# A change to a kernel

A Trainium2 kernel in Tile for eight cores. Each change is traced through the code before it is run; then its result is given, and at the end why.

## The inputs

From the reference program:

~~~python
kernel_name = 'mk_prb_d1_jaxref_r8_455eb1'
~~~

The reference program's inputs, by name, type and shape, before any split over the cores:

~~~text
L0_attn_hidden_states: bfloat16 [1, 1024, 512]
L0_attn_in_proj_w: bfloat16 [18560, 512]
L0_attn_conv_w: bfloat16 [10240, 1, 4]
L0_attn_conv_b: bfloat16 [10240]
L0_attn_dt_bias: bfloat16 [128]
L0_attn_A_log: bfloat16 [128]
L0_attn_D: bfloat16 [128]
L0_attn_norm_w: bfloat16 [8192]
L0_attn_out_proj_w: bfloat16 [512, 8192]
L0_ffn_c1_w: bfloat16 [16, 512]
L0_ffn_c2_w: bfloat16 [1792, 16]
L0_ffn_w1: bfloat16 [1792, 512]
L0_ffn_w2t: bfloat16 [1792, 512]
~~~

## The kernel

This version passes the check below.

~~~python
import concourse.bass as bass
import concourse.tile as tile
from concourse import mybir
from concourse.kernels.custom_comms.mesh import (
    tile_mesh_allgather_device,
    tile_mesh_reducescatter_device,
)
ALL8 = ("core_a", "core_b", "hbm")
BF = mybir.dt.bfloat16
F32 = mybir.dt.float32
ACT = mybir.ActivationFunctionType
ALU = mybir.AluOpType
AX = mybir.AxisListType
P = 128
HID = 512
T = 1024
NC_ = T // P
KK = HID // P
H = 16
HD = 64
DIN = 8192
GRP = 1024
INT = 224
PIECES = (2, 2, 2, 1, 1)
def input_shard_spec():
    return {
        "L0_attn_dt_bias": (ALL8,),
        "L0_attn_A_log": (ALL8,),
        "L0_attn_D": (ALL8,),
        "L0_attn_norm_w": (ALL8,),
        "L0_attn_out_proj_w": (None, ALL8),
        "L0_ffn_c2_w": (ALL8, None),
        "L0_ffn_w1": (ALL8, None),
        "L0_ffn_w2t": (ALL8, None),
    }
def kernel(tc, ins, outs):
    nc = tc.nc
    x_d = ins["L0_attn_hidden_states"]
    w_d = ins["L0_attn_in_proj_w"]
    cw_d = ins["L0_attn_conv_w"]
    cb_d = ins["L0_attn_conv_b"]
    out = outs[0]
    pid = nc.sync.partition_id()
    with (
        tc.sbuf_pool(name="const", bufs=1) as cst,
        tc.sbuf_pool(name="raw", bufs=1) as rawp,
        tc.sbuf_pool(name="work", bufs=2) as wk,
        tc.psum_pool(name="ps", bufs=2) as ps,
    ):
        def psA(shape, name, dt=F32):
            return ps.tile(shape, dt, name=name, tag="A", bufs=3)
        def psY(shape, name):
            return ps.tile(shape, F32, name=name, tag="Y", bufs=3)
        def psT(shape, name, dt=BF):
            return ps.tile(shape, dt, name=name, tag="T", bufs=2)
        def r2(shape, name):
            return rawp.tile(shape, BF, name=name, tag="r2", bufs=20)
        xin = []
        for g in range(4):
            t_ = wk.tile([P, 2, HID], BF, name="xin", tag="xin", bufs=4)
            nc.sync.dma_start(out=t_[:], in_=x_d[0, g * 2 * P:(g + 1) * 2 * P, :].rearrange("(c p) k -> p c k", p=P))
            xin.append(t_)
        pida = nc.scalar.partition_id()
        wdc = rawp.tile([32, HID], BF, name="wdc")
        nc.scalar.dma_start(out=wdc[0:16, :], in_=w_d[bass.ds(pida * H + (2 * DIN + 2048), H), :])
        nc.scalar.dma_start(out=wdc[16:32, :], in_=ins["L0_ffn_c1_w"][:, :])
        wb = rawp.tile([P, 2, HID], BF, name="wb")
        for i in range(2):
            nc.scalar.dma_start(out=wb[:, i, :], in_=w_d[bass.ds(pida * P + (2 * DIN + 1024 * i), P), :])
        wx = [r2([P, 2, HID], "wx") for _ in range(4)]
        wxsrc = w_d[bass.ds(pid * GRP + DIN, GRP), :].rearrange("(p q) k -> p q k", q=8)
        for i in range(4):
            nc.sync.dma_start(out=wx[i][:], in_=wxsrc[:, i * 2:(i + 1) * 2])
        cwx = cst.tile([P, 8, 4], BF, name="cwx")
        cwb = cst.tile([P, 2, 4], BF, name="cwb")
        cbb = cst.tile([P, 2], BF, name="cbb")
        cbx = cst.tile([P, 8], BF, name="cbx")
        onesf = cst.tile([P, P], F32, name="onesf")
        nc.gpsimd.memset(onesf[:], 1.0)
        onesb = cst.tile([P, P], BF, name="onesb")
        nc.vector.memset(onesb[:], 1.0)
        def tri(name, cmp, base, pat, mult, src, dt_):
            f = cst.tile([P, P], dt_, name=name)
            nc.gpsimd.affine_select(out=f[:], in_=src[:], compare_op=cmp, fill=0.0,
                                    base=base, pattern=[[pat, P]], channel_multiplier=mult)
            return f
        ident = tri("identb", ALU.is_equal, 0, -1, 1, onesb, BF)
        alog = cst.tile([P, H], BF, name="alog")
        dtb = cst.tile([P, H], BF, name="dtb")
        dD = cst.tile([P, H], BF, name="dD")
        dDf = cst.tile([P, H], F32, name="dDf")
        for t_, nm in ((dtb, "L0_attn_dt_bias"), (alog, "L0_attn_A_log"), (dD, "L0_attn_D")):
            nc.gpsimd.dma_start(out=t_[:], in_=ins[nm][:].unsqueeze(0).broadcast_to([P, H]))
        nc.gpsimd.tensor_copy(out=dDf[:], in_=dD[:])
        le_f = tri("lef", ALU.is_ge, 0, 1, -1, onesf, F32)
        le_b = tri("leb", ALU.is_ge, 0, 1, -1, onesb, BF)
        gt_f = tri("gtf", ALU.is_gt, 0, -1, 1, onesf, F32)
        gt_b = tri("gtb", ALU.is_gt, 0, -1, 1, onesb, BF)
        mhalf = cst.tile([P, 2], F32, name="mhalf")
        nc.gpsimd.memset(mhalf[:, 0:1], -0.5)
        nc.gpsimd.memset(mhalf[:, 1:2], 0.5)
        eps = cst.tile([P, 1], F32, name="eps")
        nc.vector.memset(eps[:], 1e-5)
        nc.scalar.preload_act_table_set("natural_log_exp_and_others")
        leE = cst.tile([P, P, H], BF, name="leE")
        nc.gpsimd.tensor_copy(out=leE[:], in_=le_b[:].unsqueeze(2).broadcast_to([P, P, H]))
        wg = [r2([P, 2, HID], "wg") for _ in range(4)]
        wgsrc = w_d[bass.ds(pid * GRP, GRP), :].rearrange("(p q) k -> p q k", q=8)
        for i in range(4):
            nc.sync.dma_start(out=wg[i][:], in_=wgsrc[:, i * 2:(i + 1) * 2])
        nc.sync.dma_start(
            out=cwx[:],
            in_=cw_d[bass.ds(pid * GRP, GRP), 0, :].rearrange("(p q) k -> p q k", q=8),
        )
        nc.sync.dma_start(out=cbx[:], in_=cb_d[bass.ds(pid * GRP, GRP)].rearrange("(p q) -> p q", q=8))
        for i in range(2):
            nc.sync.dma_start(out=cwb[:, i, :], in_=cw_d[bass.ds(pid * P + (DIN + 1024 * i), P), 0, :])
            nc.sync.dma_start(out=cbb[:, i:i + 1], in_=cb_d[bass.ds(pid * P + (DIN + 1024 * i), P)].unsqueeze(1))
        w1 = rawp.tile([112, 2, HID], BF, name="w1")
        nc.sync.dma_start(out=w1[:], in_=ins["L0_ffn_w1"].rearrange("(q p) k -> p q k", q=2))
        c2 = rawp.tile([112, 2, 2, 16], BF, name="c2")
        for i in range(2):
            nc.sync.dma_start(out=c2[:, :, i, :], in_=ins["L0_ffn_c2_w"].rearrange("(q p) k -> p q k", q=2))
        w2 = cst.tile([112, 2, HID], BF, name="w2")
        nc.sync.dma_start(out=w2[:], in_=ins["L0_ffn_w2t"].rearrange("(q p) k -> p q k", q=2))
        wo = [r2([P, GRP], "wo") for _ in range(4)]
        for mb in range(4):
            nc.sync.dma_start(out=wo[mb][:], in_=ins["L0_attn_out_proj_w"][mb * P:(mb + 1) * P, :])
        nw = cst.tile([P, 8], BF, name="nw")
        for dl in range(8):
            nc.sync.dma_start(
                out=nw[dl * 16:(dl + 1) * 16, :],
                in_=ins["L0_attn_norm_w"].rearrange("(h dl q) -> dl h q", h=16, dl=8)[dl],
            )
        def cp(eng, out, in_):
            if eng is nc.scalar:
                nc.scalar.copy(out=out, in_=in_)
            else:
                eng.tensor_copy(out=out, in_=in_)
        def transpose_group(srcs, dst, width=P, eng=None, rows=P):
            n = len(srcs)
            pt = psT([P, n, width], "ptr")
            for i, s in enumerate(srcs):
                nc.tensor.transpose(pt[0:rows, i, :], s, ident[0:s.shape[0], 0:s.shape[0]])
            cp(eng or nc.vector, dst, pt[0:rows])
        xnT = cst.tile([P, KK, T], BF, name="xnT")
        def layernorm(g):
            mv = wk.tile([P, 4, 2], F32, name="mv")
            rs = wk.tile([P, 4], F32, name="rs")
            for j in range(4):
                c = g * 4 + j
                st = wk.tile([P, 6], F32, name="st")
                nc.vector.bn_stats(out=st[:], in_=xin[c // 2][:, c % 2, :])
                nc.vector.bn_aggr(out=mv[:, j, :], in_=st[:])
            nc.scalar.activation(out=rs[:], in_=mv[:, :, 1], func=ACT.Ln, bias=eps[:])
            nc.scalar.activation(out=rs[:], in_=rs[:], func=ACT.Exp, scale=-0.5)
            for j in range(4):
                c = g * 4 + j
                xn = xin[c // 2][:, c % 2, :]
                nc.vector.tensor_scalar(out=xn, in0=xn, scalar1=mv[:, j, 0:1],
                                        scalar2=rs[:, j:j + 1], op0=ALU.subtract, op1=ALU.mult)
                transpose_group([xn[:, k * P:(k + 1) * P] for k in range(KK)],
                                xnT[:, :, c * P:(c + 1) * P], eng=nc.scalar)
        wdcT = cst.tile([P, KK, 32], BF, name="wdcT")
        wbT = cst.tile([P, KK, 2, P], BF, name="wbT")
        wxT = [r2([P, KK, 2, P], "wxT") for _ in range(4)]
        layernorm(0)
        for i in range(2):
            transpose_group([wb[:, i, k * P:(k + 1) * P] for k in range(KK)], wbT[:, :, i, :], eng=nc.scalar)
        transpose_group([wdc[:, k * P:(k + 1) * P] for k in range(KK)], wdcT[:], width=32, eng=nc.scalar)
        layernorm(1)
        zp = psA([P, NC_, 32], "zp")
        for c in range(NC_):
            for k in range(KK):
                nc.tensor.matmul(zp[:, c, :], xnT[:, k, c * P:(c + 1) * P], wdcT[:, k, :],
                                 start=(k == 0), stop=(k == KK - 1))
        z = cst.tile([P, NC_, H], F32, name="z")
        nc.vector.tensor_tensor(out=z[:], in0=zp[:, :, 0:16], in1=dtb[:].unsqueeze(1).broadcast_to([P, NC_, H]),
                                op=ALU.add)
        za = cst.tile([P, NC_, H], F32, name="za")
        nc.vector.scalar_tensor_tensor(out=za[:], in0=z[:], scalar=-1.0, in1=z[:], op0=ALU.mult, op1=ALU.min)
        nc.scalar.activation(out=za[:], in_=za[:], func=ACT.Exp)
        nc.scalar.activation(out=za[:], in_=za[:], func=ACT.Ln, bias=1.0)
        dt = cst.tile([P, NC_, H], F32, name="dt")
        nc.vector.scalar_tensor_tensor(out=dt[:], in0=z[:], scalar=0.0, in1=za[:], op0=ALU.max, op1=ALU.add)
        Ab = cst.tile([P, H], F32, name="Ab")
        nc.scalar.activation(out=Ab[:], in_=alog[:], func=ACT.Exp)
        a = cst.tile([P, NC_, H], F32, name="a")
        nc.vector.scalar_tensor_tensor(out=a[:], in0=dt[:], scalar=-1.0,
                                       in1=Ab[:].unsqueeze(1).broadcast_to([P, NC_, H]),
                                       op0=ALU.mult, op1=ALU.mult)
        abf = cst.tile([P, NC_, H], BF, name="abf")
        nc.vector.tensor_copy(out=abf[:], in_=a[:])
        cums = psA([P, 3, NC_ * H], "cums")
        af = a[:].rearrange("p c h -> p (c h)")
        nc.tensor.matmul(cums[:, 0, :], le_f[:], af, start=True, stop=True)
        nc.tensor.matmul(cums[:, 1, :], gt_f[:], af, start=True, stop=True)
        nc.tensor.matmul(cums[:, 2, :], onesf[:], af, start=True, stop=True)
        edec = cst.tile([P, 3, NC_, H], F32, name="edec")
        nc.scalar.activation(out=edec[:].rearrange("p s c h -> p s (c h)"), in_=cums[:], func=ACT.Exp)
        for q in range(8):
            transpose_group([wx[q // 2][:, q % 2, k * P:(k + 1) * P] for k in range(KK)], wxT[q // 2][:, :, q % 2, :],
                            eng=(nc.vector if q % 2 else nc.scalar))
        PAD = 3
        bpre = cst.tile([P, 2, PAD + T], BF, name="bpre")
        nc.vector.memset(bpre[:, :, 0:PAD], 0.0)
        xpre = cst.tile([P, 8, 2, PAD + 512], BF, name="xpre")
        nc.vector.memset(xpre[:, :, 0, 0:PAD], 0.0)
        cwxf = cst.tile([P, 8, 4], F32, name="cwxf")
        cwbf = cst.tile([P, 2, 4], F32, name="cwbf")
        dgb = cst.tile([P, 2, 4, P], BF, name="dgb")
        BCT = cst.tile([P, 2, T], BF, name="BCT")
        Btok = cst.tile([P, NC_, P], BF, name="Btok")
        def proj1(dst, lhs, th, eng):
            pp = psA([P, 512], "pp")
            for k in range(KK):
                nc.tensor.matmul(pp[:], lhs(k), xnT[:, k, th * 512:(th + 1) * 512],
                                 start=(k == 0), stop=(k == KK - 1))
            cp(eng, dst, pp[:])
        def proj(th):
            t0 = th * 512
            for i in range(2):
                proj1(bpre[:, i, PAD + t0:PAD + t0 + 512], lambda k: wbT[:, k, i, :], th, nc.vector)
            for q in range(8):
                proj1(xpre[:, q, th, PAD:], lambda k: wxT[q // 2][:, k, q % 2, :], th,
                      nc.vector if th == 0 and q % 2 else nc.scalar)
                if th == 0:
                    nc.gpsimd.tensor_copy(out=xpre[:, q, 1, 0:PAD], in_=xpre[:, q, 0, 512:])
        proj(0)
        L = cst.tile([P, NC_, H, P], BF, name="L")
        Rs = {}
        def makeR(c, eng):
            R = wk.tile([P, P, H], BF, name="R", tag="r4", bufs=3)
            eng.tensor_tensor(out=R[:], in0=leE[:], in1=abf[:, c, :].unsqueeze(1).broadcast_to([P, P, H]),
                              op=ALU.mult)
            Rs[c] = R
        for c in range(NC_):
            makeR(c, nc.gpsimd if c in (2, 5, 7) else nc.vector)
            R = Rs[c]
            for b in range(4):
                df = psY([P, 32, H], "df")
                nc.tensor.matmul(df[:].rearrange("p i h -> p (i h)"), gt_b[:],
                                 R[:, b * 32:(b + 1) * 32, :].rearrange("p i h -> p (i h)"), start=True, stop=True)
                nc.scalar.activation(out=L[:, c, :, b * 32:(b + 1) * 32].rearrange("p h i -> p i h"),
                                     in_=df[:], func=ACT.Exp)
        dtbf = cst.tile([P, NC_, H], BF, name="dtbf")
        nc.vector.tensor_copy(out=dtbf[:], in_=dt[:])
        e_b = cst.tile([P, NC_, H], BF, name="e_b")
        nc.vector.tensor_copy(out=e_b[:], in_=edec[:, 0])
        wdec = cst.tile([P, NC_, H], BF, name="wdec")
        nc.vector.tensor_tensor(out=wdec[:], in0=edec[:, 1], in1=dt[:], op=ALU.mult)
        sdec = cst.tile([P, NC_, H], BF, name="sdec")
        nc.vector.tensor_copy(out=sdec[:], in_=edec[:, 2])
        uhl = cst.tile([P, NC_, 2, 16], BF, name="uhl")
        nc.vector.tensor_copy(out=uhl[:, :, 0, :], in_=zp[:, :, 16:32])
        nc.vector.tensor_tensor(out=uhl[:, :, 1, :], in0=zp[:, :, 16:32], in1=uhl[:, :, 0, :], op=ALU.subtract)
        nc.vector.tensor_copy(out=cwxf[:], in_=cwx[:])
        nc.vector.tensor_copy(out=cwbf[:], in_=cwb[:])
        for i in range(2):
            for k in range(4):
                nc.vector.tensor_scalar(out=dgb[:, i, k, :], in0=ident[:], scalar1=cwbf[:, i, k:k + 1],
                                        scalar2=None, op0=ALU.mult)
        def conv_bc(th):
            t0 = th * 512
            for i in range(2):
                pp = psA([P, 512], "pp")
                for k in range(4):
                    nc.tensor.matmul(pp[:], dgb[:, i, k, :], bpre[:, i, t0 + k:t0 + k + 512],
                                     start=(k == 0), stop=(k == 3))
                nc.scalar.activation(out=BCT[:, i, t0:t0 + 512], in_=pp[:], func=ACT.Silu, bias=cbb[:, i:i + 1])
            transpose_group([BCT[:, 0, t0 + c * P:t0 + (c + 1) * P] for c in range(4)],
                            Btok[:, th * 4:(th + 1) * 4, :], eng=nc.scalar)
        def conv_x(th):
            for q in range(8):
                ta = wk.tile([P, 2, 512], BF, name="ta", tag="xin", bufs=4)
                tb = wk.tile([P, 2, 512], BF, name="tb", tag="xin", bufs=4)
                for k in range(4):
                    nc.vector.tensor_scalar(out=(ta if k < 2 else tb)[:, k % 2, :], in0=xpre[:, q, th, k:k + 512],
                                            scalar1=cwxf[:, q, k:k + 1], scalar2=None, op0=ALU.mult)
                nc.vector.tensor_tensor(out=ta[:], in0=ta[:], in1=tb[:], op=ALU.add)
                nc.gpsimd.tensor_tensor(out=xpre[:, q, th, PAD:], in0=ta[:, 0, :], in1=ta[:, 1, :], op=ALU.add)
        def conv_silu(th):
            for q in range(8):
                nc.scalar.activation(out=xpre[:, q, th, PAD:], in_=xpre[:, q, th, PAD:], func=ACT.Silu,
                                     bias=cbx[:, q:q + 1])
        uT = cst.tile([32, NC_, P], BF, name="uT")
        w1T = cst.tile([P, KK, 2, 112], BF, name="w1T")
        c2T = cst.tile([32, 2, 112], BF, name="c2T")
        wgT = cst.tile([P, KK, 8, P], BF, name="wgT")
        woT = cst.tile([P, 8, HID], BF, name="woT")
        nwf = cst.tile([P, 8], F32, name="nwf")
        wop = [r2([P, 8, 8, 16], "wop") for _ in range(4)]
        def gate_weights():
            for q in range(8):
                transpose_group([wg[q // 2][:, q % 2, k * P:(k + 1) * P] for k in range(KK)], wgT[:, :, q, :], eng=nc.vector)
        def ffn_weights():
            for q in range(2):
                transpose_group([w1[:, q, k * P:(k + 1) * P] for k in range(KK)], w1T[:, :, q, :], width=112)
            transpose_group([c2[:, q].rearrange("p i k -> p (i k)") for q in range(2)], c2T[:], width=112, rows=32)
            transpose_group([uhl[:, c].rearrange("p i k -> p (i k)") for c in range(NC_)], uT[:], rows=32,
                            eng=nc.scalar)
        def out_weights():
            nc.vector.tensor_copy(out=nwf[:], in_=nw[:])
            for mb in range(4):
                nc.scalar.copy(out=wop[mb][:].rearrange("p q dl h -> p h dl q"),
                               in_=wo[mb][:].rearrange("p (h dl q) -> p h dl q", h=16, dl=8, q=8))
            for q in range(8):
                pt = psT([P, 4, P], "ptr")
                for mb in range(4):
                    nc.tensor.transpose(pt[:, mb, :], wop[mb][:, q].rearrange("p dl h -> p (dl h)"), ident[:])
                nc.vector.tensor_scalar(out=woT[:, q, :], in0=pt[:].rearrange("p a b -> p (a b)"),
                                        scalar1=nwf[:, q:q + 1], scalar2=None, op0=ALU.mult)
        diagD = cst.tile([P, H, P], BF, name="diagD")
        for h in range(H):
            nc.gpsimd.tensor_scalar(out=diagD[:, h, :], in0=ident[:], scalar1=dDf[:, h:h + 1], scalar2=None,
                                    op0=ALU.mult)
        def bch(t_, n=HD):
            return t_.unsqueeze(1).broadcast_to([P, n, H])
        def stage1(c):
            D = {}
            tsl = slice(c * P, (c + 1) * P)
            sg = r2([P, 8, 8, H], "sg")
            xt = r2([P, 8, 8, H], "xt")
            xs = r2([P, HD, H], "xs")
            D.update(sg=sg, xt=xt, xs=xs)
            pt = psT([P, 8, H, 8], "ptx")
            for q in range(8):
                nc.tensor.transpose(pt[:, q].rearrange("p h d -> p (h d)"),
                                    xpre[:, q, c // 4, PAD + (c % 4) * P:PAD + (c % 4 + 1) * P], ident[:])
            nc.scalar.copy(out=xt[:].rearrange("p q d h -> p q h d"), in_=pt[:])
            xtf = xt[:].rearrange("p q d h -> p (q d) h")
            D["xtf"] = xtf
            nc.vector.tensor_tensor(out=xs[:], in0=xtf, in1=bch(dtbf[:, c, :]), op=ALU.mult)
            if c < NC_ - 1:
                xw = r2([P, HD, H], "xw")
                D["xw"] = xw
                nc.gpsimd.tensor_tensor(out=xw[:], in0=xtf, in1=bch(wdec[:, c, :]), op=ALU.mult)
            gm = psT([P, P], "gm", F32)
            nc.tensor.matmul(gm[:], BCT[:, 0, tsl], BCT[:, 1, tsl], start=True, stop=True)
            Gm = wk.tile([P, P], BF, name="Gm")
            nc.vector.tensor_tensor(out=Gm[:], in0=gm[:], in1=le_b[:], op=ALU.mult)
            nc.vector.tensor_tensor(out=L[:, c], in0=L[:, c],
                                    in1=Gm[:].unsqueeze(1).broadcast_to([P, H, P]), op=ALU.mult)
            for hf in range(2):
                gp = psA([P, 4, H, 8], "gp")
                for k in range(KK):
                    nc.tensor.matmul(gp[:].rearrange("p q h d -> p (q h d)"), xnT[:, k, tsl],
                                     wgT[:, k, hf * 4:(hf + 1) * 4, :].rearrange("p q c -> p (q c)"),
                                     start=(k == 0), stop=(k == KK - 1))
                nc.scalar.activation(out=sg[:, hf * 4:(hf + 1) * 4].rearrange("p q d h -> p q h d"),
                                     in_=gp[:], func=ACT.Silu)
            fp = psA([P, 2, INT], "fp")
            for k in range(KK):
                nc.tensor.matmul(fp[:, 0, :], xnT[:, k, tsl], w1T[:, k].rearrange("p q c -> p (q c)"),
                                 start=(k == 0), stop=(k == KK - 1))
            nc.tensor.matmul(fp[:, 1, :], uT[:, c, :], c2T[:].rearrange("p q c -> p (q c)"),
                             start=True, stop=True)
            mx = wk.tile([P, 7], F32, name="mx")
            iv = fp[:, 1, :].rearrange("p (b s) -> p b s", s=32)
            nc.vector.tensor_reduce(out=mx[:], in_=iv, axis=AX.X, op=ALU.max)
            mk = wk.tile([P, 7, 32], BF, name="mk")
            nc.vector.tensor_tensor(out=mk[:], in0=iv, in1=mx[:].unsqueeze(2).broadcast_to([P, 7, 32]), op=ALU.is_ge)
            hm = wk.tile([P, INT], BF, name="hm", bufs=3)
            nc.vector.scalar_tensor_tensor(out=hm[:], in0=fp[:, 0, :], scalar=0.0,
                                           in1=mk[:].rearrange("p b s -> p (b s)"), op0=ALU.max, op1=ALU.mult)
            D["hm"] = hm
            return D
        state = {"S": None, "piece": 0}
        piece_of = [(p, j, n) for p, n in enumerate(PIECES) for j in range(n)]
        def stage2a(c, D):
            tsl = slice(c * P, (c + 1) * P)
            Sprev = state["S"]
            u = None
            if c > 0:
                t1 = wk.tile([P, HD, H], BF, name="t1")
                for hf in range(2):
                    cs = psY([P, 32, H], "cs")
                    nc.tensor.matmul(cs[:].rearrange("p d h -> p (d h)"), BCT[:, 1, tsl],
                                     Sprev[:, hf * 32:(hf + 1) * 32, :].rearrange("p d h -> p (d h)"),
                                     start=True, stop=True)
                    nc.vector.tensor_tensor(out=t1[:, hf * 32:(hf + 1) * 32, :], in0=cs[:],
                                            in1=bch(e_b[:, c, :], 32), op=ALU.mult)
                u = t1[:]
            if c < NC_ - 1:
                Snew = wk.tile([P, HD, H], BF, name="Sst")
                if c > 0:
                    Sd = wk.tile([P, HD, H], BF, name="Sd", bufs=1)
                    nc.gpsimd.tensor_tensor(out=Sd[:], in0=Sprev[:], in1=bch(sdec[:, c, :]), op=ALU.mult)
                for hf in range(2):
                    dS = psY([P, 32, H], "dS")
                    hs = slice(hf * 32, (hf + 1) * 32)
                    nc.tensor.matmul(dS[:].rearrange("p d h -> p (d h)"), Btok[:, c, :],
                                     D["xw"][:, hs, :].rearrange("p d h -> p (d h)"), start=True, stop=True)
                    nc.scalar.copy(out=Snew[:, hs, :], in_=dS[:])
                if c > 0:
                    nc.vector.tensor_tensor(out=Snew[:], in0=Snew[:], in1=Sd[:], op=ALU.add)
                state["S"] = Snew
            D["u"] = u
        def stage2b(c, D):
            u = D["u"]
            y = wk.tile([P, HD, H], BF, name="y")
            for hf in range(2):
                Yd = psY([P, 8, HD], "Yd")
                for h in range(8):
                    nc.tensor.matmul(Yd[:, h, :], L[:, c, hf * 8 + h, :], D["xs"][:, :, hf * 8 + h],
                                     start=True, stop=False)
                    nc.tensor.matmul(Yd[:, h, :], diagD[:, hf * 8 + h, :], D["xtf"][:, :, hf * 8 + h],
                                     start=False, stop=True)
                hs = slice(hf * 8, (hf + 1) * 8)
                nc.scalar.copy(out=y[:, :, hs].rearrange("p d h -> p h d"), in_=Yd[:])
            if u is not None:
                nc.vector.tensor_tensor(out=y[:], in0=y[:], in1=u, op=ALU.add)
            nc.vector.tensor_tensor(out=y[:], in0=y[:], in1=D["sg"][:].rearrange("p q d h -> p (q d) h"), op=ALU.mult)
            D["y"] = y
        def stage3(c, D):
            yf = D["y"][:].rearrange("p d h -> p (d h)")
            sq = wk.tile([P, GRP], BF, name="sq", bufs=1)
            ssq = wk.tile([P, 1], F32, name="ssq")
            nc.scalar.activation(out=sq[:], in_=yf, func=ACT.Square, accum_out=ssq[:])
            ms = wk.tile([P, 1], F32, name="ms")
            rr = wk.tile([P, 2], F32, name="rr")
            nc.gpsimd.tensor_scalar(out=ms[:], in0=ssq[:], scalar1=1.0 / GRP, scalar2=1e-5, op0=ALU.mult, op1=ALU.add)
            nc.gpsimd.tensor_tensor(out=rr[:], in0=ms[:].broadcast_to([P, 2]), in1=mhalf[:], op=ALU.pow)
            yT = wk.tile([P, 8, P], BF, name="yT")
            transpose_group([yf[:, q * P:(q + 1) * P] for q in range(8)], yT[:], eng=nc.scalar)
            hs = wk.tile([P, INT], BF, name="hs")
            nc.vector.tensor_scalar(out=hs[:], in0=D["hm"][:], scalar1=rr[:, 1:2], scalar2=None, op0=ALU.mult)
            hT = wk.tile([112, 2, P], BF, name="hT")
            transpose_group([hs[:, q * 112:(q + 1) * 112] for q in range(2)], hT[:], rows=112, eng=nc.scalar)
            p1 = psA([P, HID], "p1")
            for q in range(8):
                nc.tensor.matmul(p1[:], yT[:, q, :], woT[:, q, :], start=(q == 0), stop=False)
            for q in range(2):
                nc.tensor.matmul(p1[:], hT[:, q, :], w2[:, q, :], start=False, stop=(q == 1))
            pc, j, n = piece_of[c]
            if j == 0:
                state["part"] = wk.tile([P, n, HID], BF, name="part")
            part = state["part"]
            nc.scalar.activation(out=part[:, j, :], in_=p1[:], func=ACT.Copy, scale=rr[:, 0:1])
            return (c - j, n, part) if j == n - 1 else None
        def reduce_piece(c0, n, part):
            xr = wk.tile([P, n, HID], BF, name="xin", tag="xin", bufs=4)
            nc.sync.dma_start(out=xr[:], in_=x_d[0, c0 * P:(c0 + n) * P, :].rearrange("(c p) k -> p c k", p=P))
            mine = wk.tile([P, n, HID // 8], BF, name="mine")
            tile_mesh_reducescatter_device(
                tc, mine[:], part[:], "R p c (S f) -> S p c f", replica_groups=[list(range(8))])
            return c0, n, mine, xr
        def gather_piece(c0, n, mine, xr):
            every = wk.tile([P, n, 8, HID // 8], BF, name="every")
            tile_mesh_allgather_device(
                tc, every[:], mine[:], "R p c f -> S p c R f", replica_groups=[list(range(8))])
            fin = every[:].rearrange("p c r f -> p c (r f)")
            nc.vector.tensor_tensor(out=fin, in0=fin, in1=xr[:], op=ALU.add)
            nc.sync.dma_start(
                out=out[0, c0 * P:(c0 + n) * P, :].rearrange("(c p) m -> p c m", p=P), in_=fin)
        conv_x(0)
        proj(1)
        conv_bc(0)
        conv_silu(0)
        ffn_weights()
        gate_weights()
        conv_bc(1)
        conv_x(1)
        conv_silu(1)
        out_weights()
        with tc.manual_schedule(engines={mybir.EngineType.Pool}):
            Ds = {0: stage1(0), 1: stage1(1)}
            red = gat = None
            for c in range(NC_ + 1):
                if c < NC_:
                    stage2a(c, Ds[c])
                if c + 2 < NC_:
                    Ds[c + 2] = stage1(c + 2)
                if red:
                    gat = reduce_piece(*red)
                    red = None
                if c < NC_:
                    stage2b(c, Ds[c])
                if c > 0:
                    red = stage3(c - 1, Ds.pop(c - 1))
                if gat:
                    gather_piece(*gat)
                    gat = None
            gather_piece(*reduce_piece(*red))
~~~

## The check

Each version is built for the chip and then run in the instruction-level simulator with its race detector on. The run must end, and the outputs must be finite and agree with the reference within bounds. A version can fail by a data race, a semaphore race, a deadlock, NaN or inf, wrong values, a read of memory that it has not written, or a refusal by the build. The simulator fills memory that was never written with NaN and refuses most reads of bytes that still belong to an earlier tile. Tile gives a tile its slot at its first write; tiles of one tag take their slots in the order in which the code first writes them, while other ready work may be reordered; a deadlock over slots is found when the kernel is built.

## Change 1, to the kernel above

~~~diff
--- before.py
+++ after.py
@@ -22,6 +22,7 @@
 GRP = 1024
 INT = 224
 PIECES = (2, 2, 2, 1, 1)
+LOOK = 2
 def input_shard_spec():
     return {
         "L0_attn_dt_bias": (ALL8,),
@@ -316,42 +317,139 @@
                                     op0=ALU.mult)
         def bch(t_, n=HD):
             return t_.unsqueeze(1).broadcast_to([P, n, H])
-        def stage1(c):
-            D = {}
-            tsl = slice(c * P, (c + 1) * P)
-            sg = r2([P, 8, 8, H], "sg")
+        Ds = {}
+        piece_of = [(p, j, n) for p, n in enumerate(PIECES) for j in range(n)]
+        state = {"S": None, "part": None}
+        def rms(c):
+            D = Ds[c]
+            ms = wk.tile([P, 1], F32, name="ms")
+            rr = wk.tile([P, 2], F32, name="rr")
+            nc.gpsimd.tensor_scalar(out=ms[:], in0=D["ssq"][:], scalar1=1.0 / GRP, scalar2=1e-5,
+                                    op0=ALU.mult, op1=ALU.add)
+            nc.gpsimd.tensor_tensor(out=rr[:], in0=ms[:].broadcast_to([P, 2]), in1=mhalf[:], op=ALU.pow)
+            D["rr"] = rr
+        def state_decay(c):
+            if 0 < c < NC_ - 1:
+                Sd = wk.tile([P, HD, H], BF, name="Sd", bufs=1)
+                nc.gpsimd.tensor_tensor(out=Sd[:], in0=state["S"][:], in1=bch(sdec[:, c, :]), op=ALU.mult)
+                Ds[c]["Sd"] = Sd
+        def cross(c):
+            if c == 0:
+                return
+            t1 = wk.tile([P, HD, H], BF, name="t1")
+            for hf in range(2):
+                cs = psY([P, 32, H], "cs")
+                nc.tensor.matmul(cs[:].rearrange("p d h -> p (d h)"), BCT[:, 1, c * P:(c + 1) * P],
+                                 state["S"][:, hf * 32:(hf + 1) * 32, :].rearrange("p d h -> p (d h)"),
+                                 start=True, stop=True)
+                nc.vector.tensor_tensor(out=t1[:, hf * 32:(hf + 1) * 32, :], in0=cs[:],
+                                        in1=bch(e_b[:, c, :], 32), op=ALU.mult)
+            Ds[c]["t1"] = t1
+        def ffn_scale(c):
+            D = Ds[c]
+            hs = wk.tile([P, INT], BF, name="hs")
+            nc.vector.tensor_scalar(out=hs[:], in0=D["hm"][:], scalar1=D["rr"][:, 1:2], scalar2=None, op0=ALU.mult)
+            D["hs"] = hs
+        def new_state(c):
+            if c == NC_ - 1:
+                return
+            D = Ds[c]
+            Snew = wk.tile([P, HD, H], BF, name="Sst")
+            for hf in range(2):
+                dS = psY([P, 32, H], "dS")
+                hs = slice(hf * 32, (hf + 1) * 32)
+                nc.tensor.matmul(dS[:].rearrange("p d h -> p (d h)"), Btok[:, c, :],
+                                 D["xw"][:, hs, :].rearrange("p d h -> p (d h)"), start=True, stop=True)
+                nc.scalar.copy(out=Snew[:, hs, :], in_=dS[:])
+            if c > 0:
+                nc.vector.tensor_tensor(out=Snew[:], in0=Snew[:], in1=D["Sd"][:], op=ALU.add)
+            state["S"] = Snew
+        def ydiag(c, hf):
+            D = Ds[c]
+            if hf == 0:
+                D["y"] = wk.tile([P, HD, H], BF, name="y")
+            y = D["y"]
+            Yd = psY([P, 8, HD], "Yd")
+            for h in range(8):
+                nc.tensor.matmul(Yd[:, h, :], L[:, c, hf * 8 + h, :], D["xs"][:, :, hf * 8 + h],
+                                 start=True, stop=False)
+                nc.tensor.matmul(Yd[:, h, :], diagD[:, hf * 8 + h, :], D["xtf"][:, :, hf * 8 + h],
+                                 start=False, stop=True)
+            hs = slice(hf * 8, (hf + 1) * 8)
+            nc.scalar.copy(out=y[:, :, hs].rearrange("p d h -> p h d"), in_=Yd[:])
+        def ygate(c):
+            D = Ds[c]
+            y = D["y"]
+            if c > 0:
+                nc.vector.tensor_tensor(out=y[:], in0=y[:], in1=D["t1"][:], op=ALU.add)
+            nc.vector.tensor_tensor(out=y[:], in0=y[:], in1=D["sg"][:].rearrange("p q d h -> p (q d) h"), op=ALU.mult)
+        def ysquare(c):
+            D = Ds[c]
+            sq = wk.tile([P, GRP], BF, name="sq", bufs=1)
+            D["ssq"] = wk.tile([P, 1], F32, name="ssq")
+            nc.scalar.activation(out=sq[:], in_=D["y"][:].rearrange("p d h -> p (d h)"), func=ACT.Square,
+                                 accum_out=D["ssq"][:])
+        def ytrans(c):
+            D = Ds[c]
+            yf = D["y"][:].rearrange("p d h -> p (d h)")
+            D["yT"] = wk.tile([P, 8, P], BF, name="yT")
+            transpose_group([yf[:, q * P:(q + 1) * P] for q in range(8)], D["yT"][:], eng=nc.scalar)
+        def htrans(c):
+            D = Ds[c]
+            D["hT"] = wk.tile([112, 2, P], BF, name="hT")
+            transpose_group([D["hs"][:, q * 112:(q + 1) * 112] for q in range(2)], D["hT"][:], rows=112, eng=nc.scalar)
+        def outproj(c):
+            D = Ds.pop(c)
+            p1 = psA([P, HID], "p1")
+            for q in range(8):
+                nc.tensor.matmul(p1[:], D["yT"][:, q, :], woT[:, q, :], start=(q == 0), stop=False)
+            for q in range(2):
+                nc.tensor.matmul(p1[:], D["hT"][:, q, :], w2[:, q, :], start=False, stop=(q == 1))
+            pc, j, n = piece_of[c]
+            if j == 0:
+                state["part"] = wk.tile([P, n, HID], BF, name="part")
+            part = state["part"]
+            nc.scalar.activation(out=part[:, j, :], in_=p1[:], func=ACT.Copy, scale=D["rr"][:, 0:1])
+            return (c - j, n, part) if j == n - 1 else None
+        def xtok(c):
+            D = Ds[c] = {}
             xt = r2([P, 8, 8, H], "xt")
-            xs = r2([P, HD, H], "xs")
-            D.update(sg=sg, xt=xt, xs=xs)
             pt = psT([P, 8, H, 8], "ptx")
             for q in range(8):
                 nc.tensor.transpose(pt[:, q].rearrange("p h d -> p (h d)"),
                                     xpre[:, q, c // 4, PAD + (c % 4) * P:PAD + (c % 4 + 1) * P], ident[:])
             nc.scalar.copy(out=xt[:].rearrange("p q d h -> p q h d"), in_=pt[:])
-            xtf = xt[:].rearrange("p q d h -> p (q d) h")
-            D["xtf"] = xtf
-            nc.vector.tensor_tensor(out=xs[:], in0=xtf, in1=bch(dtbf[:, c, :]), op=ALU.mult)
+            D["xtf"] = xt[:].rearrange("p q d h -> p (q d) h")
+        def xscale(c):
+            D = Ds[c]
+            D["xs"] = r2([P, HD, H], "xs")
+            nc.vector.tensor_tensor(out=D["xs"][:], in0=D["xtf"], in1=bch(dtbf[:, c, :]), op=ALU.mult)
             if c < NC_ - 1:
-                xw = r2([P, HD, H], "xw")
-                D["xw"] = xw
-                nc.gpsimd.tensor_tensor(out=xw[:], in0=xtf, in1=bch(wdec[:, c, :]), op=ALU.mult)
+                D["xw"] = r2([P, HD, H], "xw")
+                nc.gpsimd.tensor_tensor(out=D["xw"][:], in0=D["xtf"], in1=bch(wdec[:, c, :]), op=ALU.mult)
+        def gmat(c):
+            tsl = slice(c * P, (c + 1) * P)
             gm = psT([P, P], "gm", F32)
             nc.tensor.matmul(gm[:], BCT[:, 0, tsl], BCT[:, 1, tsl], start=True, stop=True)
             Gm = wk.tile([P, P], BF, name="Gm")
             nc.vector.tensor_tensor(out=Gm[:], in0=gm[:], in1=le_b[:], op=ALU.mult)
             nc.vector.tensor_tensor(out=L[:, c], in0=L[:, c],
                                     in1=Gm[:].unsqueeze(1).broadcast_to([P, H, P]), op=ALU.mult)
-            for hf in range(2):
-                gp = psA([P, 4, H, 8], "gp")
-                for k in range(KK):
-                    nc.tensor.matmul(gp[:].rearrange("p q h d -> p (q h d)"), xnT[:, k, tsl],
-                                     wgT[:, k, hf * 4:(hf + 1) * 4, :].rearrange("p q c -> p (q c)"),
-                                     start=(k == 0), stop=(k == KK - 1))
-                nc.scalar.activation(out=sg[:, hf * 4:(hf + 1) * 4].rearrange("p q d h -> p q h d"),
-                                     in_=gp[:], func=ACT.Silu)
+        def gate(c, hf):
+            D = Ds[c]
+            if hf == 0:
+                D["sg"] = r2([P, 8, 8, H], "sg")
+            gp = psA([P, 4, H, 8], "gp")
+            for k in range(KK):
+                nc.tensor.matmul(gp[:].rearrange("p q h d -> p (q h d)"), xnT[:, k, c * P:(c + 1) * P],
+                                 wgT[:, k, hf * 4:(hf + 1) * 4, :].rearrange("p q c -> p (q c)"),
+                                 start=(k == 0), stop=(k == KK - 1))
+            nc.scalar.activation(out=D["sg"][:, hf * 4:(hf + 1) * 4].rearrange("p q d h -> p q h d"),
+                                 in_=gp[:], func=ACT.Silu)
+        def ffn(c):
             fp = psA([P, 2, INT], "fp")
             for k in range(KK):
-                nc.tensor.matmul(fp[:, 0, :], xnT[:, k, tsl], w1T[:, k].rearrange("p q c -> p (q c)"),
+                nc.tensor.matmul(fp[:, 0, :], xnT[:, k, c * P:(c + 1) * P], w1T[:, k].rearrange("p q c -> p (q c)"),
                                  start=(k == 0), stop=(k == KK - 1))
             nc.tensor.matmul(fp[:, 1, :], uT[:, c, :], c2T[:].rearrange("p q c -> p (q c)"),
                              start=True, stop=True)
@@ -360,86 +458,12 @@
             nc.vector.tensor_reduce(out=mx[:], in_=iv, axis=AX.X, op=ALU.max)
             mk = wk.tile([P, 7, 32], BF, name="mk")
             nc.vector.tensor_tensor(out=mk[:], in0=iv, in1=mx[:].unsqueeze(2).broadcast_to([P, 7, 32]), op=ALU.is_ge)
-            hm = wk.tile([P, INT], BF, name="hm", bufs=3)
+            hm = wk.tile([P, INT], BF, name="hm", bufs=4)
             nc.vector.scalar_tensor_tensor(out=hm[:], in0=fp[:, 0, :], scalar=0.0,
                                            in1=mk[:].rearrange("p b s -> p (b s)"), op0=ALU.max, op1=ALU.mult)
-            D["hm"] = hm
-            return D
-        state = {"S": None, "piece": 0}
-        piece_of = [(p, j, n) for p, n in enumerate(PIECES) for j in range(n)]
-        def stage2a(c, D):
-            tsl = slice(c * P, (c + 1) * P)
-            Sprev = state["S"]
-            u = None
-            if c > 0:
-                t1 = wk.tile([P, HD, H], BF, name="t1")
-                for hf in range(2):
-                    cs = psY([P, 32, H], "cs")
-                    nc.tensor.matmul(cs[:].rearrange("p d h -> p (d h)"), BCT[:, 1, tsl],
-                                     Sprev[:, hf * 32:(hf + 1) * 32, :].rearrange("p d h -> p (d h)"),
-                                     start=True, stop=True)
-                    nc.vector.tensor_tensor(out=t1[:, hf * 32:(hf + 1) * 32, :], in0=cs[:],
-                                            in1=bch(e_b[:, c, :], 32), op=ALU.mult)
-                u = t1[:]
-            if c < NC_ - 1:
-                Snew = wk.tile([P, HD, H], BF, name="Sst")
-                if c > 0:
-                    Sd = wk.tile([P, HD, H], BF, name="Sd", bufs=1)
-                    nc.gpsimd.tensor_tensor(out=Sd[:], in0=Sprev[:], in1=bch(sdec[:, c, :]), op=ALU.mult)
-                for hf in range(2):
-                    dS = psY([P, 32, H], "dS")
-                    hs = slice(hf * 32, (hf + 1) * 32)
-                    nc.tensor.matmul(dS[:].rearrange("p d h -> p (d h)"), Btok[:, c, :],
-                                     D["xw"][:, hs, :].rearrange("p d h -> p (d h)"), start=True, stop=True)
-                    nc.scalar.copy(out=Snew[:, hs, :], in_=dS[:])
-                if c > 0:
-                    nc.vector.tensor_tensor(out=Snew[:], in0=Snew[:], in1=Sd[:], op=ALU.add)
-                state["S"] = Snew
-            D["u"] = u
-        def stage2b(c, D):
-            u = D["u"]
-            y = wk.tile([P, HD, H], BF, name="y")
-            for hf in range(2):
-                Yd = psY([P, 8, HD], "Yd")
-                for h in range(8):
-                    nc.tensor.matmul(Yd[:, h, :], L[:, c, hf * 8 + h, :], D["xs"][:, :, hf * 8 + h],
-                                     start=True, stop=False)
-                    nc.tensor.matmul(Yd[:, h, :], diagD[:, hf * 8 + h, :], D["xtf"][:, :, hf * 8 + h],
-                                     start=False, stop=True)
-                hs = slice(hf * 8, (hf + 1) * 8)
-                nc.scalar.copy(out=y[:, :, hs].rearrange("p d h -> p h d"), in_=Yd[:])
-            if u is not None:
-                nc.vector.tensor_tensor(out=y[:], in0=y[:], in1=u, op=ALU.add)
-            nc.vector.tensor_tensor(out=y[:], in0=y[:], in1=D["sg"][:].rearrange("p q d h -> p (q d) h"), op=ALU.mult)
-            D["y"] = y
-        def stage3(c, D):
-            yf = D["y"][:].rearrange("p d h -> p (d h)")
-            sq = wk.tile([P, GRP], BF, name="sq", bufs=1)
-            ssq = wk.tile([P, 1], F32, name="ssq")
-            nc.scalar.activation(out=sq[:], in_=yf, func=ACT.Square, accum_out=ssq[:])
-            ms = wk.tile([P, 1], F32, name="ms")
-            rr = wk.tile([P, 2], F32, name="rr")
-            nc.gpsimd.tensor_scalar(out=ms[:], in0=ssq[:], scalar1=1.0 / GRP, scalar2=1e-5, op0=ALU.mult, op1=ALU.add)
-            nc.gpsimd.tensor_tensor(out=rr[:], in0=ms[:].broadcast_to([P, 2]), in1=mhalf[:], op=ALU.pow)
-            yT = wk.tile([P, 8, P], BF, name="yT")
-            transpose_group([yf[:, q * P:(q + 1) * P] for q in range(8)], yT[:], eng=nc.scalar)
-            hs = wk.tile([P, INT], BF, name="hs")
-            nc.vector.tensor_scalar(out=hs[:], in0=D["hm"][:], scalar1=rr[:, 1:2], scalar2=None, op0=ALU.mult)
-            hT = wk.tile([112, 2, P], BF, name="hT")
-            transpose_group([hs[:, q * 112:(q + 1) * 112] for q in range(2)], hT[:], rows=112, eng=nc.scalar)
-            p1 = psA([P, HID], "p1")
-            for q in range(8):
-                nc.tensor.matmul(p1[:], yT[:, q, :], woT[:, q, :], start=(q == 0), stop=False)
-            for q in range(2):
-                nc.tensor.matmul(p1[:], hT[:, q, :], w2[:, q, :], start=False, stop=(q == 1))
-            pc, j, n = piece_of[c]
-            if j == 0:
-                state["part"] = wk.tile([P, n, HID], BF, name="part")
-            part = state["part"]
-            nc.scalar.activation(out=part[:, j, :], in_=p1[:], func=ACT.Copy, scale=rr[:, 0:1])
-            return (c - j, n, part) if j == n - 1 else None
+            Ds[c]["hm"] = hm
         def reduce_piece(c0, n, part):
-            xr = wk.tile([P, n, HID], BF, name="xin", tag="xin", bufs=4)
+            xr = wk.tile([P, n, HID], BF, name="xr", tag="xin", bufs=4)
             nc.sync.dma_start(out=xr[:], in_=x_d[0, c0 * P:(c0 + n) * P, :].rearrange("(c p) k -> p c k", p=P))
             mine = wk.tile([P, n, HID // 8], BF, name="mine")
             tile_mesh_reducescatter_device(
@@ -449,6 +473,8 @@
             every = wk.tile([P, n, 8, HID // 8], BF, name="every")
             tile_mesh_allgather_device(
                 tc, every[:], mine[:], "R p c f -> S p c R f", replica_groups=[list(range(8))])
+            return c0, n, every, xr
+        def store_piece(c0, n, every, xr):
             fin = every[:].rearrange("p c r f -> p c (r f)")
             nc.vector.tensor_tensor(out=fin, in0=fin, in1=xr[:], op=ALU.add)
             nc.sync.dma_start(
@@ -463,22 +489,55 @@
         conv_x(1)
         conv_silu(1)
         out_weights()
-        with tc.manual_schedule(engines={mybir.EngineType.Pool}):
-            Ds = {0: stage1(0), 1: stage1(1)}
-            red = gat = None
+        ET = mybir.EngineType
+        with tc.manual_schedule(engines={ET.Pool, ET.PE, ET.Activation, ET.DVE}):
+            for c in range(LOOK):
+                xtok(c)
+                gmat(c)
+                xscale(c)
+                for hf in range(2):
+                    gate(c, hf)
+                ffn(c)
+            red = gat = sto = None
             for c in range(NC_ + 1):
-                if c < NC_:
-                    stage2a(c, Ds[c])
-                if c + 2 < NC_:
-                    Ds[c + 2] = stage1(c + 2)
+                a, o, f = c < NC_, c > 0, c + LOOK < NC_
+                if o:
+                    rms(c - 1)
+                if a:
+                    state_decay(c)
+                    cross(c)
+                if o:
+                    ffn_scale(c - 1)
                 if red:
                     gat = reduce_piece(*red)
                     red = None
-                if c < NC_:
-                    stage2b(c, Ds[c])
-                if c > 0:
-                    red = stage3(c - 1, Ds.pop(c - 1))
+                if a:
+                    new_state(c)
+                    ydiag(c, 0)
+                if f:
+                    xtok(c + LOOK)
+                    gate(c + LOOK, 0)
+                if a:
+                    ydiag(c, 1)
+                    ygate(c)
+                if o:
+                    ytrans(c - 1)
+                    htrans(c - 1)
+                if f:
+                    gmat(c + LOOK)
+                    xscale(c + LOOK)
+                    gate(c + LOOK, 1)
+                    ffn(c + LOOK)
+                if a:
+                    ysquare(c)
+                if sto:
+                    store_piece(*sto)
+                    sto = None
                 if gat:
-                    gather_piece(*gat)
+                    sto = gather_piece(*gat)
                     gat = None
-            gather_piece(*reduce_piece(*red))
+                if o:
+                    red = outproj(c - 1)
+            if sto:
+                store_piece(*sto)
+            store_piece(*gather_piece(*reduce_piece(*red)))
~~~

### Trace

**Step 1. Hunks in order.**
- `LOOK = 2`: a constant.
- `stage1/2a/2b/3` split into `rms, state_decay, cross, ffn_scale, new_state, ydiag, ygate, ysquare, ytrans, htrans, outproj, xtok, xscale, gmat, gate, ffn`. Tags r2 (20), A (3), Y (3), T (2), and, `hm` apart, wk tags of 2 or 1.
- `hm` goes from `bufs=3` to `bufs=4`.
- `xr` gets a new name and keeps tag `xin`.
- `gather_piece` returns; `store_piece` does the add and the store.
- `manual_schedule` now covers Pool, PE, Activation and DVE. The loop is reordered and a tail is added.

**Step 2. Names and keys.** Does every `D[...]` exist before its read? `xtok` does `D = Ds[c] = {}`, and it is first for each c: the prologue for 0 and 1, trip c for c+2. Nothing writes `Ds[c+2]` earlier. `Sd` is written for c=1..6, and `new_state` reads it under `if c > 0` after returning at 7. `t1` is written for c>0 and read by `ygate` for c>0. `xw` exists for c<7 and is read only for c<7. `rr` is set in `rms(c-1)` and read in `ffn_scale` and `outproj` of the same trip. `ssq` is set by `ysquare(c-1)` one trip earlier. `Ds.pop` comes last, in `outproj`. `a, o, f = ...` rebinds the old tile name `a`; its readers (`abf`, `af`) were already traced, and no closure uses it.

**Step 3. State recurrence.** Trip 0: no decay, no cross, `new_state(0)` makes S0. Trip 1: `state_decay(1)` and `cross(1)` read S0, then `new_state(1)` writes the other `Sst` slot and adds Sd. Trip 2: S2 takes S0's slot, whose last readers were in trip 1. Trip 7: `cross(7)` reads S6 and no new state is made. The values match the old order. `Sd` has one slot: written and read within each trip.

**Step 4. Can four engines in code order block on slots?** With every manual engine in code order, a cycle needs a tile whose slot is freed only by a later instruction. The tags:
- `y` (2): trip c writes y(c) while y(c-1) waits for `ytrans(c-1)`; y(c-2) was last read in trip c-1. Two are live, two are held.
- `hm` (4): at `ffn(c+2)` the live ones are c, c+1 and c+2; c-1 went at `ffn_scale(c-1)`. Three.
- `rr`, `ms`, `hs`, `yT`, `hT`: written and consumed in the same trip. `ssq`: two at most. `sq`: one and never read.
- r2: xt, xs, xw and sg for three chunks make 12. The twenty weight tiles have their last readers in the `wx` transposes, `proj(1)`, `gate_weights` and `out_weights`, all before the block.

Nothing here waits forward.

**Step 5. PSUM.** 3+3+2 is eight banks. `ptx` is 8·128·2 = 2048 bytes, `Yd`, `cs`, `dS`, `gp` and `p1` 2048, `fp` 1792. Each function ends by evacuating its own tile, so PE at the fourth A tile waits for an ACT or DVE reader already earlier in code. In trip 3 the Y sequence is cs, cs, dS, dS, Yd(0), Yd(1), each read before the third successor. Interleaving `xtok` and `gate` between the halves of Yd touches only T and A. In `Yd`, each column block opens with `start=True` and closes before the next opens. The Trainium skill's PSUM page says that a first_mm clears bits over the bank and not data, so finished blocks keep their sums. `outproj` opens one group per bank.

**Step 6. L and the operands.** `gmat(c)` multiplies `L[:, c]` once: prologue for 0 and 1, trip c for c+2, always before `ydiag` of that chunk. `ygate` follows both halves of `ydiag` and both `gate` halves of its chunk. `ytrans(c-1)` and `ysquare(c-1)` both read y after gating. No Pool instruction names PSUM: `rms`, `Sd` and `xw` are SBUF only. For Pool reading what another Q7 core wrote: ms to rr is per partition, and Tile generates the waits.

**Step 7. Pieces.** Outproj runs for chunk c-1 in trip c.
- Piece 0 completes in trip 2, is reduced and gathered in trip 3, stored in trip 4.
- Piece 1: trip 4, 5, 6.
- Piece 2: trip 6, 7, 8.
- Piece 3 (chunk 6): completes in trip 7, is reduced in trip 8. In trip 8 `store_piece` of piece 2 comes first, then the gather of piece 3 sets `sto`.
- Piece 4 (chunk 7): `red` from trip 8. The tail stores piece 3, then reduces, gathers and stores piece 4.

All eight chunks are stored once. `part`: piece 4 takes piece 2's slot, reduced in trip 7. `every`: at most two. `xr`: pieces 2 and 3 overlap in trip 8, two of four slots. `sto` is cleared before it is set again.

**Step 8. Cross-core wait in the DVE or ACT order.** If the reduce helper places work on DVE, does it hold something that a peer needs to send? It stands after `ffn_scale(c-1)`; the peers' `part` was written by `outproj` in the previous trip. All cores run the same order, so execution in code order makes progress. The helpers' bodies are left out; their internal order cannot be checked.

**Step 9. Space.** Growth is one `hm` slot, 224·2 = 448 bytes, but the total is high. Padded to 32 bytes:
- const 111584: L 32768, xpre 16480, xnT, wgT and woT 8192 each, leE, BCT and diagD 4096 each, bpre 4128, the rest 21344.
- raw 20·2048 + 1024 + 2048 + 2048 + 128 = 46208.
- work: xin 8192, R 12288, t1, Sst, y, yT, part, every 4096 each, Sd and sq 2048 each, hm 1792, hT 1024, hs and mk 896 each, Gm and mine 512 each, small tiles 448. Sum 55232.

The total is 213024, against the Trainium skill's SBUF page of about 208 KiB usable (212992): 32 bytes over. Before the change it was 212576.

Is that figure the builder's bound? A reduce-scatter must receive the peers' blocks in SBUF before an engine adds them: 8·2·64·2 = 2048 bytes for a two-chunk piece. With that, the passing version would already stand at 214624, above 212992. So the limit in force is probably looser than the approximate figure, or the helper's storage lies elsewhere. The printed lines do not settle it, and it stays the main doubt.

**Step 10. Weighing.** Dataflow, slot order, PSUM use and piece bookkeeping close. The riskiest new access is the held `every`/`xr` across a trip, closed by `if sto: store_piece(*sto)` standing before `sto = gather_piece(*gat)`. What remains is a space refusal over 448 bytes, or a hidden order inside the mesh helpers under the wider manual schedule. The forecast is a pass.

Verdict before the run: it passes the check (chance of passing: 79 in 100).

### Result

The version was refused by the build.

~~~text
ValueError: Not enough space for pool "work" with 53.9375 kb per partition, max_allocated=0 in MemoryType.SB. There was 53.75 kb per partition left
Pool allocated at kernel.py:55
~~~

## Trying a fix

Step 9 found this: its 55232 bytes for `work` are the message's 53.9375 kb, but 53.75 kb, 55040 bytes, was left, so 192 must go. `hm` at `bufs=4` added 448. Step 4 counts only three live `hm`, so the fourth slot is the surplus.

~~~diff
--- before.py
+++ after.py
@@ -459,5 +459,5 @@
             mk = wk.tile([P, 7, 32], BF, name="mk")
             nc.vector.tensor_tensor(out=mk[:], in0=iv, in1=mx[:].unsqueeze(2).broadcast_to([P, 7, 32]), op=ALU.is_ge)
-            hm = wk.tile([P, INT], BF, name="hm", bufs=4)
+            hm = wk.tile([P, INT], BF, name="hm", bufs=3)
             nc.vector.scalar_tensor_tensor(out=hm[:], in0=fp[:, 0, :], scalar=0.0,
                                            in1=mk[:].rearrange("p b s -> p (b s)"), op0=ALU.max, op1=ALU.mult)
~~~

With three `hm` slots `work` takes 54784 bytes, 256 below the 55040 left. `ffn(c + LOOK)` writes into the slot of chunk c-1, whose last reader `ffn_scale(c - 1)` stands earlier in the same trip and on the same DVE order, so no wait points forward. The refusal came before scheduling, so a slot deadlock or a race around the mesh helpers under the wider manual schedule could still show. The order traced gives no sign of one. Chance of passing: 84 in 100.

The patched version passed the check.

The run confirms that three `hm` slots let the build through and that the split functions and the wider manual order pass; it was not run on a chip. The patch cures the fault and gives up only the fourth slot, since the write and the read of `hm` both stand on DVE in code order. No printed line or message shows the forecast's "The refusal came before scheduling". No other printed place needs mending.

## Why change 1 failed

The deciding rule comes from the message: a pool must fit in what the earlier pools leave, and the code supplies the size asked for. Before the change `hm` had `bufs=3`, and the pool fitted with 256 bytes to spare. The other edits to it add nothing: `xr` keeps `tag="xin", bufs=4`, and the split functions carry over the old tiles with their counts.

On a chip. The build refuses this version, so no program exists and nothing reaches a chip.

The trace in hindsight. Step 9 found the fault and then argued it away. Its sums stand on recount. The message puts the real ceiling at 212832, 160 bytes below the 212992 that the trace took from the page's approximate figure, so the excess is 192 and not 32.

The false step is the sentence that a reduce-scatter "must receive the peers' blocks in SBUF", from which "the limit in force is probably looser" followed. No printed line allocates such a buffer, and a collective with `reduce=` can read its peers' sources directly. The computed overrun should have outweighed that guess: the old total fitted the known figure and the new one did not.

To carry over. When a change adds or enlarges a tile or raises a `bufs` count in a kernel whose padded SBUF total is near 208 KiB, add up every pool that is open at the same time and let an overrun, however small, decide. That figure is approximate, so a total just below it is not yet shown to fit. Do not offset it with a guess about a helper's unseen storage.
